# A change to a kernel

A Trainium2 kernel in Tile. Each change is traced through the code before it is run; then its result is given, and at the end why.

## The inputs

From the reference program:

~~~python
kernel_name = 'mk_gnn_resnorm_d1_gnn_128_8f17db'
def setup_inputs(seed: int = 0):
    np.random.seed(seed)
    _w = jnp.asarray
    def _rec_inputs():
        import jax
        import jax.numpy as jnp
        _gk = jax.random.key(seed)
        x = -0.0008691 + 1 * jax.random.normal(jax.random.fold_in(_gk, 1), (50000, 128), jnp.float32)
        _s = jax.random.randint(jax.random.fold_in(_gk, 2), (800000,), 0, 50000, jnp.int32)
        _d = jax.random.randint(jax.random.fold_in(_gk, 3), (800000,), 0, 50000, jnp.int32)
        _loop = jnp.arange(50000, dtype=jnp.int32)
        src = jnp.concatenate([_s, _d, _loop])
        dst = jnp.concatenate([_d, _s, _loop])
        _o = jnp.argsort(dst, stable=True)
        src = src[_o]
        dst = dst[_o]
        edge_type_2 = jax.random.randint(jax.random.fold_in(_gk, 12), (1650000,), 0, 2, jnp.int32)
        return x, src, dst, edge_type_2
    x, src, dst, edge_type_2 = _rec_inputs()
    def _L0_gnn_setup():
        import jax, jax.numpy as jnp
        import numpy as np
        IN_DIM = 128
        OUT_DIM = 128
        N_NODES = 10000
        N_EDGES = 640000
        key = jax.random.key(seed)
        ks = jax.random.split(key, 9)
        X = jax.random.normal(ks[0], (N_NODES, IN_DIM), dtype=jnp.float32)
        edge_index = jax.random.randint(ks[1], (2, N_EDGES), 0, N_NODES, dtype=jnp.int64)
        edge_types = jax.random.randint(ks[2], (N_EDGES,), 0, 2, dtype=jnp.int64)
        s = 1.0 / np.sqrt(IN_DIM)
        W_data = jax.random.uniform(ks[3], (OUT_DIM, IN_DIM), minval=-s, maxval=s, dtype=jnp.float32)
        b_data = jax.random.uniform(ks[4], (OUT_DIM,), minval=-s, maxval=s, dtype=jnp.float32)
        W_control = jax.random.uniform(ks[5], (OUT_DIM, IN_DIM), minval=-s, maxval=s, dtype=jnp.float32)
        b_control = jax.random.uniform(ks[6], (OUT_DIM,), minval=-s, maxval=s, dtype=jnp.float32)
        W_self = jax.random.uniform(ks[7], (OUT_DIM, IN_DIM), minval=-s, maxval=s, dtype=jnp.float32)
        b_self = jax.random.uniform(ks[8], (OUT_DIM,), minval=-s, maxval=s, dtype=jnp.float32)
        return {'X': X, 'edge_index': edge_index, 'edge_types': edge_types, 'W_data': W_data, 'b_data': b_data, 'W_control': W_control, 'b_control': b_control, 'W_self': W_self, 'b_self': b_self}
    _L0_gnn_all = _L0_gnn_setup()
    _L0_gnn_in = {k: v for k, v in _L0_gnn_all.items() if k in ('W_data', 'b_data', 'W_control', 'b_control', 'W_self', 'b_self', )}
    del _L0_gnn_all
    return {
        "x": x,
        "src": src,
        "dst": dst,
        "edge_type_2": edge_type_2,
        "L0_gnn_W_data": _L0_gnn_in["W_data"],
        "L0_gnn_b_data": _L0_gnn_in["b_data"],
        "L0_gnn_W_control": _L0_gnn_in["W_control"],
        "L0_gnn_b_control": _L0_gnn_in["b_control"],
        "L0_gnn_W_self": _L0_gnn_in["W_self"],
        "L0_gnn_b_self": _L0_gnn_in["b_self"],
    }
~~~

## The kernel

This version passes the check below. Parts that the changes do not touch are left out, as marked.

~~~python
import numpy as np
from contextlib import ExitStack
from itertools import zip_longest
import concourse.bacc as bacc
import concourse.bass as bass
import concourse.tile as tile
from concourse import mybir
from concourse._compat import with_exitstack
from concourse.bass_utils import run_bass_kernel_spmd
from concourse.masks import make_identity
F32 = mybir.dt.float32
BF16 = mybir.dt.bfloat16
# ... lines 13 to 23 left out
E = 1650000
P = 128
# ... lines 26 to 28 left out
R = 12
W = 60
Q = 2
PASS = 6
B = 112
C = R * Q
F = 46
LATE = 10
FX = LATE + F
TURNS = (12, 12)
S = sum(TURNS)
# ... lines 40 to 42 left out
R1 = R + 1
C1 = Q * R1
SIZES = [P] * R
SIZE = sum(SIZES)
CE = Q * SIZE
BE = CE + Q * (F + S)
NBLK = 2 + (E + LATE - CE) // BE
REST = E + LATE - CE - (NBLK - 2) * BE
REST_ROWS = [min(n, max(0, REST - q * SIZE - sum(SIZES[:r]))) for q in range(Q) for r, n in enumerate(SIZES)]
RCH = sum(n > 0 for n in REST_ROWS)
assert len(SIZES) == R and sum(REST_ROWS) == REST
GB = 10
GROUPS = -(-NBLK // GB)
GC = GB * C1
AHEAD = 2
SLOTS = 10
RAHEAD = 5
LOOP = 2048.0
# ... lines 61 to 63 left out
NCH = CPP * P
# ... lines 65 to 72 left out
TBL = GROUPS * GB
GS = GB * Q
PAD = 16
SPAN = 8
WIDE = SPAN * B
WG = -(-NBLK // SPAN)
CLAMPED = "it was clamped to this"
def plain(b):
    return b == 0 or b >= NBLK - 1
def row_bcast(ap, n=P):
    return bass.AP(tensor=ap.tensor, offset=ap.offset, ap=[[0, n], *ap.ap])
def straight(ctx, tc, c, x, x_t, edges_t, edges_f, src_x, dst_first, first_p, out):
    nc = tc.nc
# ... lines 86 to 97 stand in the diff
    idx0 = keep.tile([P, C1], I32, name="idx0")
    nc.sync.dma_start(idx0, edges_t[:, :C1])
# ... lines 100 to 110 stand in the diff
    nc.gpsimd.affine_select(out=below, in_=ones_b, pattern=[[1, P]], compare_op=ALU.is_gt, fill=0.0,
                            base=0, channel_multiplier=-1)
    nc.vector.tensor_copy(num_ps, num)
    rank_no = keep.tile([P, FX], F32, name="rank_no")
    nc.vector.tensor_scalar(rank_no, num[:, :FX], -LOOP - LATE, None, op0=ALU.add)
    nc.vector.tensor_copy(rank_no_ps, rank_no)
    node_no = keep.tile([Q * FX, 2 * P], F32, name="node_no")
    nc.gpsimd.iota(node_no, pattern=[[1, 2 * P]], base=1, channel_multiplier=0,
                   allow_small_or_imprecise_dtypes=True)
    to_row = keep.tile([P, 2, P], BF16, name="to_row")
    nc.vector.memset(to_row, 0.0)
    for t in range(2):
        nc.vector.memset(to_row[:, t, t:t + 1], 1.0)
    bias = keep.tile([3, D], F32, name="bias")
    for i, b in enumerate((c["b_data"], c["b_ctrl"], c["b_self"])):
        nc.scalar.dma_start(bias[i:i + 1, :], row_bcast(b, 1))
    ones_f = keep.tile([P, 1], F32, name="ones_f")
    nc.vector.memset(ones_f, 1.0)
    runs = keep.tile([P, 4, PAD + GS + 1], F32, name="runs")
    nc.vector.memset(runs, 0.0)
    fills_f = keep.tile([P, 1], F32, name="fills_f")
    nc.vector.memset(fills_f, float(F))
    last_f = keep.tile([P, 1], F32, name="last_f")
    nc.vector.memset(last_f, float(COLS - 1))
    row_of = keep.tile([GB, 2, GB], BF16, name="row_of")
# ... lines 136 to 141 stand in the diff
    most = keep.tile([P, GROUPS], F32, name="most")
    one_g = {}
    def load_edges(g):
        t = eds.tile([1, GB * X], I32, name="one_g")
        nc.sync.dma_start(t, src_x[None, g * GB * X:(g + 1) * GB * X])
        one_g[g] = t
        t = eds.tile([P, 3, GB, C1], I32, name="sdt", bufs=1)
        nc.sync.dma_start(t.rearrange("p m b c -> p (m b c)"), edges_t[:, g * 3 * GC:(g + 1) * 3 * GC])
        f = eds.tile([GB, 3, Q * FX], I32, name="sdt_f", bufs=1)
        nc.sync.dma_start(f.rearrange("b m f -> b (m f)"), edges_f[g * GB:(g + 1) * GB, :])
        loads[g] = {n: t[:, m] for m, n in enumerate("sdt")} | {n + "f": f[:, m] for m, n in enumerate("sdt")}
# ... lines 153 to 159 left out
    nc.vector.memset(base[:, NBLK - 1:, :], float(N - B))
    before = keep.tile([P, BL, 1], F32, name="before")
    nc.vector.tensor_scalar(before, base, -1.0, None, op0=ALU.add)
    begin = keep.tile([P, BL, Q], F32, name="begin")
    nc.vector.tensor_tensor(begin, first_i, base.to_broadcast([P, BL, Q]), op=ALU.subtract)
    nc.vector.tensor_scalar(begin, begin, 0.0, float(B - W), op0=ALU.max, op1=ALU.min)
    two_p = keep.tile([GB, 2, Q * GROUPS], I32, name="two_p")
    nc.sync.dma_start(two_p, first_p.rearrange("b (m g) -> b m g", m=2))
    base_p = keep.tile([GB, Q * GROUPS], F32, name="base_p")
    nc.vector.tensor_scalar(base_p, two_p[:, 1, :], 0.0, float(N - B), op0=ALU.max, op1=ALU.min)
    begin_p = keep.tile([GB, Q * GROUPS], F32, name="begin_p")
    nc.vector.tensor_tensor(begin_p, two_p[:, 0, :], base_p, op=ALU.subtract)
    nc.vector.tensor_scalar(begin_p, begin_p, 0.0, float(B - W), op0=ALU.max, op1=ALU.min)
    nc.vector.tensor_tensor(begin_p, begin_p, base_p, op=ALU.add)
    nc.vector.tensor_tensor(begin, begin, base.to_broadcast([P, BL, Q]), op=ALU.add)
# ... lines 175 to 180 left out
    shift = keep.tile([1, NBLK], F32, name="shift")
    def block_numbers():
        nc.vector.memset(bases_f, float(N - B))
        nc.vector.tensor_copy(bases_f[:, :NBLK], base[0:1, :NBLK, 0])
        nc.vector.tensor_scalar(wide, first_of_span[:, :, 0:1].to_broadcast([1, WG, SPAN]), float(N - WIDE), None, op0=ALU.min)
        nc.vector.tensor_tensor(within, first_of_span, wide, op=ALU.subtract)
        nc.vector.tensor_tensor(at_i[:, :NBLK, :Q], begin[0:1, :NBLK, :], base[0:1, :NBLK].to_broadcast([1, NBLK, Q]),
                                op=ALU.subtract)
        nc.vector.tensor_scalar(at_i[:, :, 3], within.rearrange("o w s -> o (w s)"), 0.0, float(WIDE - B), op0=ALU.max, op1=ALU.min)
        nc.vector.tensor_scalar(base_i[:, :, 0], wide[:, :, 0], 4.0, None, op0=ALU.mult)
        nc.vector.tensor_scalar(base_i[:, :, 1:1 + SPAN], first_of_span, float(ROW), None, op0=ALU.mult)
        nc.vector.memset(shift, 0.0)
        nc.vector.tensor_tensor(shift[:, 1:], base[0:1, 1:NBLK, 0], base[0:1, :NBLK - 1, 0], op=ALU.subtract)
        nc.vector.tensor_scalar(at_i[:, :NBLK, 2], shift, 0.0, float(B), op0=ALU.max, op1=ALU.min)
# ... lines 195 to 201 left out
    def columns_of(d, t, first, name):
        nz = eds.tile(list(d.shape), F32, name="nz" + name, bufs=1)
        one = ones_f[:d.shape[0], :, None] if len(d.shape) == 3 else ones_f[:d.shape[0], :]
        nc.vector.scalar_tensor_tensor(nz, t, 0.0, one.to_broadcast(list(d.shape)), op0=ALU.not_equal, op1=ALU.mult)
        rel = eds.tile(list(d.shape), F32, name="rel" + name, bufs=1)
        for r, a, f in first(rel, d):
            nc.vector.tensor_tensor(r, a, f, op=ALU.subtract)
        col = eds.tile(list(d.shape), F32, name="col" + name, bufs=1 if name else 2)
        nc.vector.scalar_tensor_tensor(col, nz, float(W), rel, op0=ALU.mult, op1=ALU.add)
        return col, rel, nz
    def check(d, rel, at, name):
        chk = eds.tile(list(d.shape), F32, name="chk" + name, bufs=1)
        nc.vector.scalar_tensor_tensor(chk, d, float(DST_PAD), rel, op0=ALU.is_lt, op1=ALU.mult)
        axes = AX.XY if len(d.shape) == 3 else AX.X
        nc.vector.tensor_reduce(at[0], chk, axes, ALU.min)
        nc.vector.tensor_reduce(at[1], chk, axes, ALU.max)
    def packed(src, col):
        lim = eds.tile(list(col.shape), F32, name="lim", bufs=1)
        nc.vector.scalar_tensor_tensor(lim, col, 0.0, last_f[:, :, None].to_broadcast(list(col.shape)),
                                       op0=ALU.max, op1=ALU.min)
# ... lines 222 to 227 stand in the diff
        steps = "p b (q r) -> p b q r"
        def first_of(rel, d):
            yield (rel.rearrange(steps, r=R1), d.rearrange(steps, r=R1),
                   first[:, :, :, None].to_broadcast([P, GB, Q, R1]))
        def first_of_f(rel, d):
# ... lines 233 to 248 stand in the diff
        check(a["df"], rel_f, [stats[:GB, 1, m, g:g + 1] for m in range(2)], "_f")
        v = packed(a["s"], col)
        v_f = eds.tile([GB, 3, Q * FX], BF16, name="v_f")
        hi = eds.tile([GB, Q * FX], I32, name="hi", bufs=1)
        nc.vector.tensor_single_scalar(hi, a["sf"], COLS.bit_length() - 1, op=ALU.logical_shift_right)
        with nc.allow_low_precision(reason="whole numbers below 256 times a power of two"):
            nc.vector.scalar_tensor_tensor(v_f[:, 0, :], col_f, 0.0, last_f[:GB].to_broadcast([GB, Q * FX]),
                                           op0=ALU.max, op1=ALU.min)
            nc.vector.scalar_tensor_tensor(v_f[:, 1, :], hi, -float(COLS), a["sf"], op0=ALU.mult, op1=ALU.add)
            nc.vector.scalar_tensor_tensor(v_f[:, 2, :], v_f[:, 1, :], -1.0, a["sf"], op0=ALU.mult, op1=ALU.add)
        cb = eds.tile([P, GB, C1], F32, name="cb")
# ... lines 260 to 267 stand in the diff
        nc.vector.scalar_tensor_tensor(up[:, 0, PAD + 1:], rank[:, :, R], -1.0, fills_f.to_broadcast([P, GS]),
                                       op0=ALU.mult, op1=ALU.add)
        if g == 0:
            nc.vector.memset(up[:, 0, PAD:PAD + 1 + at], 0.0)
        else:
            nc.vector.tensor_tensor(up[:, 0, PAD:PAD + 1], late_g[g - 1][:, GS:], late_g[g - 1][:, GS:], op=ALU.max)
        by, i = 1, 0
        while by <= GS:
            nc.vector.tensor_tensor(up[:, 1 - i, PAD:], up[:, i, PAD:], up[:, i, PAD - by:PAD + GS + 1 - by], op=ALU.add)
            by, i = 2 * by, 1 - i
        total = up[:, i, PAD:]
        least, by, i = up[:, i, :], 1, 0
        while by <= GS:
            nc.vector.tensor_tensor(low[:, i, PAD:], least[:, PAD:], least[:, PAD - by:PAD + GS + 1 - by], op=ALU.min)
            least, by, i = low[:, i, :], 2 * by, 1 - i
        late = eds.tile([P, GS + 1], F32, name="late")
# ... lines 284 to 286 left out
            nc.vector.tensor_reduce(most[:, g:g + 1], late[:, at + 1:n + 1], AX.X, ALU.max)
        else:
            nc.vector.memset(most[:, g:g + 1], 0.0)
        of_step = rk.rearrange("p b (q r) -> p (b q) r", r=R1)
        nc.vector.tensor_tensor(of_step, of_step, late[:, :GS, None].to_broadcast([P, GS, R1]), op=ALU.subtract)
        stay = eds.tile([P, GB, C1], F32, name="stay")
        nc.vector.scalar_tensor_tensor(stay, rk, F - LOOP, v, op0=ALU.is_ge, op1=ALU.mult)
        col_g[g], rk_g[g], stay_g[g], cb_g[g], vp_g[g] = col, rk, stay, cb, v_f
        if g == GROUPS - 1:
            idxs[NBLK - 1] = a["s"][:, NBLK - 1 - g * GB, :]
    def spread(b):
# ... lines 298 to 312 stand in the diff
                                rank_no_ps[:, None, :].to_broadcast([P, C1, FX]), op=ALU.is_equal)
        new = fil.tile([P, C1, FX], F32, name="new", bufs=1)
        nc.vector.tensor_tensor(new.rearrange("p (q r) f -> p q r f", r=R1), m.rearrange("p (q r) f -> p q r f", r=R1),
                                vf.rearrange("p (q f) -> p q f", f=FX)[:, :, None, :].to_broadcast([P, Q, R1, FX]),
                                op=ALU.mult)
        v = fil.tile([P, C1], F32, name="v_new")
        nc.vector.tensor_reduce(v, new, AX.X, ALU.add)
        vi = fil.tile([P, C1], I32, name="vi")
        nc.vector.tensor_tensor(vi, v, stay_g[g][:, i, :], op=ALU.add)
        idx = fil.tile([P, C1], I32, name="idx", bufs=RAHEAD + 2)
        nc.vector.tensor_single_scalar(idx, vi, COLS.bit_length() - 1, op=ALU.logical_shift_right)
        nc.vector.scalar_tensor_tensor(col_g[g][:, i, :], idx, -float(COLS), vi, op0=ALU.mult, op1=ALU.add)
# ... lines 325 to 331 stand in the diff
    def left_out_columns(b):
        if not plain(b):
            pc = sums_at[b % 2]
            nc.tensor.matmul(pc, bys.pop(b).rearrange("p q f -> p (q f)"), ones_b[:, 0:1], start=True, stop=True)
            pcs[b] = pc
    def left_out_matrix(b):
        if not plain(b):
            z = fil.tile([Q * FX, 2, P], BF16, name="z", bufs=RAHEAD + 1)
            at = fil.tile([Q * FX, 1], F32, name="at")
            nc.vector.tensor_copy(at, pcs.pop(b))
            nc.vector.tensor_scalar(z.rearrange("p t n -> p (t n)"), node_no, at, None, op0=ALU.is_equal)
            zs[b] = z
    def left_out_numbers(b):
        if not plain(b):
            z = zs.pop(b)
            pl = ps_l.tile([P, 3, P], F32, name="pl")
            nc.tensor.matmul(pl[:, :2, :].rearrange("p t n -> p (t n)"), ones_b[:Q * FX, :],
                             z.rearrange("p t n -> p (t n)"), start=True, stop=True)
            for t in range(2):
                nc.tensor.matmul(pl[:, 2, :], to_row[:Q * FX, t, :], z[:, t, :], start=t == 0, stop=t == 1)
            pls[b] = pl
    def left_out_rows(b):
        if not plain(b):
            rows = pls[b][:, :2, :B]
            nc.vector.tensor_tensor(rows, rows, xTs[b][:, None, :].to_broadcast([P, 2, B]), op=ALU.mult)
    def chunks_of(b, q):
        n = RCH if b == NBLK - 1 else C if b < NBLK else 0
        return range(q * R, max(q * R, min((q + 1) * R, n)))
    def column(k):
        return k // R * R1 + k % R
    def steps_of(b):
        return [q for q in range(Q) if len(chunks_of(b, q))]
    def passes_of(b):
        of = 2 if b == NBLK - 1 else PASS
        for p in range(C // of):
            q = p * of // R
            yield q, [k for k in chunks_of(b, q) if k // of == p]
# ... lines 369 to 371 left out
    x_t_bytes = x_t.bitcast(U8)
    out_bytes = out.rearrange("n d -> (n d)").bitcast(U8)
    wides, places = {}, {}
    def window(b):
        if b % SPAN:
            return
        n = min(SPAN, NBLK - b)
        w = b // SPAN
        _, regs = nc.values_load_multi_w_load_instructions(
            base_i[0:1, w, :1 + n], engines=[SP], min_val=0, max_val=(N - B) * ROW,
            skip_runtime_bounds_check_because=CLAMPED)
# ... lines 383 to 389 stand in the diff
        _, regs = nc.values_load_multi_w_load_instructions(
            at_i[0:1, b, :], engines=[DVE], min_val=0, max_val=WIDE - B, skip_runtime_bounds_check_because=CLAMPED)
        tops = [B - W] * Q + [B, WIDE - B]
        places[b] = [nc.s_assert_within(r, 0, top, skip_runtime_bounds_check_because=CLAMPED)
                     for r, top in zip(regs, tops)]
        xT = stp.tile([P, B], F32, name="xT", bufs=5)
        nc.vector.tensor_copy(xT, wides[b // SPAN][:, bass.ds(places[b][3], B)])
        xTs[b] = xT
    def onehot(b):
        g, i = divmod(b, GB)
        oh = ohp.tile([P, C1, 2 * W], F32, name="oh")
        nc.vector.tensor_tensor(oh, col_g[g][:, i, :, None].to_broadcast([P, C1, 2 * W]),
                                num_ps[:, None, :].to_broadcast([P, C1, 2 * W]), op=ALU.is_equal)
        ohs[b] = oh
    def counts(b):
        cnt = ohp.tile([P, Q, 2 * W], BF16, name="cnt")
        with nc.allow_low_precision(reason="whole numbers up to R1"):
            nc.vector.tensor_reduce(cnt, ohs[b].rearrange("p (q r) w -> p q w r", r=R1), AX.X, ALU.add)
        cnts[b] = cnt
    ROW_SLOTS = AHEAD + 2
# ... lines 410 to 412 left out
    def offsets(b):
        if not plain(b):
            g, i = divmod(b, GB)
            ats[b] = stp.tile([1, X], I32, name="at_x", bufs=AHEAD + 2)
            nc.vector.tensor_scalar(ats[b], one_g[g][:, i * X:(i + 1) * X], float(ROW), None, op0=ALU.mult)
    def part_of(n, part):
        return -(-n * part // (4 * LOADS)) * 4 if part < LOADS else n
    def single_rows(b, part):
        if part == 0:
            ys[b] = stp.tile([S, Q, D], F32, name="yx", bufs=ROW_SLOTS)
# ... lines 423 to 430 left out
        for pair in zip_longest(*both):
            for dma, sem, q, k, at, row in filter(None, pair):
                copy = dma.dma_start(ys[b][at + k:at + k + 1, q, :].bitcast(U8), x_bytes[:, bass.ds(row, ROW)])
                copy.then_inc(sem, 16)
                tc.no_tile_sem_insts.add(copy.ins.name)
# ... lines 436 to 445 left out
    def gathers(b, ks):
# ... lines 447 to 449 left out
        for k in ks:
            r = REST_ROWS[k] if b == NBLK - 1 else SIZES[k % R]
# ... lines 452 to 455 left out
            tc.no_tile_sem_insts.add(copy.ins.name)
            tc.add_to_no_dep_group(f"rows{b}_{ks[0]}", copy.ins)
        seen[i] += 16 * len(ks)
        wait = nc.tensor.wait_ge(landed[i], seen[i])
        tc.declare_fence(wait.ins, group=f"rows{b}_{ks[0]}")
        return y
    def products(b, q, ks):
        y = gathers(b, ks)
        of_step = chunks_of(b, q)
        if ks[0] == of_step[0]:
            accs[b, q] = ps.tile([P, 3, W], F32, name="acc")
        acc = accs[b, q]
        for k in ks:
            r = REST_ROWS[k] if b == NBLK - 1 else SIZES[k % R]
            nc.tensor.matmul(acc[:, :2, :].rearrange("p t w -> p (t w)"), y[:r, k % PASS, :], ohs[b][:r, column(k), :],
                             start=k == of_step[0], stop=plain(b) and k == of_step[-1])
        if ks[-1] == of_step[-1]:
            if not plain(b):
                if q == 0:
                    rows_fetched(b)
                nc.tensor.matmul(acc[:, :2, :].rearrange("p t w -> p (t w)"), ys[b][:, q, :],
                                 ohs[b][:S, q * R1 + R, :], start=False, stop=True)
            for t in range(2):
                nc.tensor.matmul(acc[:, 2, :], to_row[:, t, :], cnts[b][:, q, t * W:(t + 1) * W],
                                 start=t == 0, stop=t == 1)
    def add(b, q):
        part = sums[b % RING][:, :, bass.ds(places[b][q], W)]
        nc.vector.tensor_tensor(part, accs.pop((b, q)), part, op=ALU.add)
    def begin_sums(b):
        part = sums[b % RING][:, :, :B]
        if b == 0:
            return
        old = sums[(b - 1) % RING][:, :, bass.ds(places[b][2], B)]
        if plain(b):
            nc.vector.tensor_copy(part, old)
        else:
            nc.vector.tensor_tensor(part, pls.pop(b)[:, :, :B], old, op=ALU.add)
    def own_part(b):
        both = ps_o.tile([B, 2, D], F32, name="po")
        po, xT = both[:, 0, :], xTs.pop(b)
        nc.tensor.transpose(both[:, 1, :], xT, c["ident"])
        nc.tensor.matmul(po, xT, c["wselfT"], start=True, stop=False)
        pos[b] = both
    def layer(b):
        if b not in pos:
            own_part(b)
        a = sums[b % RING]
        po = pos[b][:, 0, :]
        nc.tensor.matmul(po, a[0:3, 2, :B], bias, start=False, stop=False)
        for t in range(2):
            nc.tensor.matmul(po, a[:, t, :B], c["wmsgT"][:, t * D:(t + 1) * D], start=False, stop=t == 1)
    def moments(b):
        h = stp.tile([B, D], F32, name="h", bufs=4)
        po = pos.pop(b)
        nc.vector.tensor_copy(h, po[:, 1, :])
        nc.vector.scalar_tensor_tensor(h, po[:, 0, :], 0.0, h, op0=ALU.max, op1=ALU.add)
        st = stp.tile([B, 6], F32, name="st")
        nc.vector.bn_stats(st, h)
        bs = together(b)
        if b == bs[0]:
            mvs[b] = stp.tile([B, 2, 2], F32, name="mv")
        mv = mvs[bs[0]][:, b - bs[0], :]
        nc.vector.bn_aggr(mv, st)
        hs[b] = h
    def together(b):
        return range(b, b + 1) if b == NBLK - 1 else range(b // 2 * 2, min(b // 2 * 2 + 2, NBLK - 1))
    def pair(b):
        return together(b) if b == together(b)[-1] else ()
    def root(bs):
        sd = stp.tile([B, 2], F32, name="sd")
        nc.scalar.activation(sd[:, :len(bs)], mvs[bs[0]][:, :len(bs), 1], AF.Sqrt, bias=c["eps"][:B, :])
        sds[bs[0]] = sd
    def store(bs):
        mv = mvs.pop(bs[0])
        rstd = stp.tile([B, 2], F32, name="rstd")
        nc.vector.reciprocal(rstd[:, :len(bs)], sds.pop(bs[0])[:, :len(bs)])
        for i, b in enumerate(bs):
            o = stp.tile([B, D], F32, name="o", bufs=4)
            nc.vector.tensor_scalar(o, hs.pop(b), mv[:, i, 0:1], rstd[:, i:i + 1], op0=ALU.subtract, op1=ALU.mult)
            os_[b] = o
    def store_rows(b):
        rows = out_bytes[bass.ds(bases.pop(b), B * ROW)].rearrange("(p e) -> p e", e=ROW)
        nc.sync.dma_start(rows, os_.pop(b).bitcast(U8))
    def find_bad():
# ... lines 540 to 549 left out
        nc.vector.tensor_scalar(bad[:, 1:2], mm[:, 1:2], float(W), None, op0=ALU.is_ge)
        gap = keep.tile([1, 5], F32, name="gap")
        nc.vector.tensor_reduce(gap[:, 3:4], within.rearrange("o w s -> o (w s)")[:, :NBLK], AX.X, ALU.min)
        nc.vector.tensor_reduce(gap[:, 4:5], within.rearrange("o w s -> o (w s)")[:, :NBLK], AX.X, ALU.max)
        nc.vector.tensor_scalar(gap[:, 3:4], gap[:, 3:4], 0.0, None, op0=ALU.is_lt)
        nc.vector.tensor_scalar(gap[:, 4:5], gap[:, 4:5], float(WIDE - B), None, op0=ALU.is_gt)
        nc.vector.tensor_reduce(gap[:, 0:1], shift, AX.X, ALU.min)
        nc.vector.tensor_reduce(gap[:, 1:2], shift, AX.X, ALU.max)
        nc.vector.tensor_scalar(gap[:, 0:1], gap[:, 0:1], 0.0, None, op0=ALU.is_lt)
        nc.vector.tensor_scalar(gap[:, 1:2], gap[:, 1:2], float(B), None, op0=ALU.is_gt)
        pb = ps_o.tile([B, 2, D], F32, name="po")[:, 0, :]
        nc.tensor.matmul(pb[:3, 0:1], bad, ones, start=True, stop=True)
        both = keep.tile([3, 1], F32, name="both")
        nc.vector.tensor_copy(both, pb[:3, 0:1])
        pc = ps_o.tile([B, 2, D], F32, name="po")[:, 0, :]
        nc.tensor.matmul(pc[:1, 0:1], both, ones[:3, 0:1], start=True, stop=True)
        nc.vector.tensor_copy(gap[:, 2:3], pc[:1, 0:1])
# ... lines 567 to 572 stand in the diff
    block_numbers()
    for b in range(1, AHEAD + 1):
        offsets(b)
# ... lines 576 to 584 stand in the diff
    for b in range(1, AHEAD):
        onehot(b)
# ... lines 587 to 603 stand in the diff
        if i == 0 and g + 1 < GROUPS:
# ... lines 605 to 669 stand in the diff
    store(pair(b))
    store_rows(b)
def general(ctx, tc, c, x, src, dst, etype, out):
    nc = tc.nc
    ident, eps, wmsgT, wselfT = c["ident"], c["eps"], c["wmsgT"], c["wselfT"]
    const = ctx.enter_context(tc.tile_pool(name="gen", bufs=1))
    dram = ctx.enter_context(tc.tile_pool(name="dram", bufs=1, space=bass.MemoryType.DRAM))
    table = dram.tile([N, 2 * D], F32, name="table")
    cext = dram.tile([2, NCH], F32, name="cext")
    bounds = dram.tile([2, QB * P], I32, name="bounds")
    node = const.tile([P, NB], F32, name="node")
# ... lines 681 to 693 left out
    with tc.tile_pool(name="tab", bufs=2) as tab, \
            tc.tile_pool(name="rng", bufs=2) as rng, \
            tc.tile_pool(name="rng1", bufs=1) as rng1, \
            tc.tile_pool(name="tab_ps", bufs=2, space=bass.MemoryType.PSUM) as tab_ps:
# ... lines 698 to 711 left out
        nc.vector.tensor_scalar(hi, lo, float(NB), None, op0=ALU.add)
        PIECES = 8
        W = NCH // PIECES
        part_f = rng1.tile([P, QB, PIECES], F32, name="part_f")
        part_l = rng1.tile([P, QB, PIECES], F32, name="part_l")
        for i in range(PIECES):
            ext = rng.tile([P, 2, W], F32, name="ext")
            for m in range(2):
                nc.scalar.dma_start(ext[:, m, :], row_bcast(cext[m, i * W:(i + 1) * W]))
            num_f = rng.tile([P, W], F32, name="num_f")
            nc.gpsimd.iota(num_f, pattern=[[1, W]], base=i * W - int(BIG), channel_multiplier=0,
                           allow_small_or_imprecise_dtypes=True)
            num_l = rng.tile([P, W], F32, name="num_l")
            nc.gpsimd.iota(num_l, pattern=[[1, W]], base=i * W + 1, channel_multiplier=0,
                           allow_small_or_imprecise_dtypes=True)
            for q in range(QB):
                s_f = rng.tile([P, W], F32, name="s_f")
                nc.vector.scalar_tensor_tensor(s_f, ext[:, 1, :], lo[:, q:q + 1], num_f,
                                               op0=ALU.is_ge, op1=ALU.mult)
                nc.vector.tensor_reduce(part_f[:, q, i:i + 1], s_f, AX.X, ALU.min)
                s_l = rng.tile([P, W], F32, name="s_l")
                nc.vector.scalar_tensor_tensor(s_l, ext[:, 0, :], hi[:, q:q + 1], num_l,
                                               op0=ALU.is_lt, op1=ALU.mult)
# ... lines 735 to 739 left out
        nc.vector.tensor_scalar(fl_i[:, 0, :], fl[:, 0, :], BIG, None, op0=ALU.add)
# ... lines 741 to 751 left out
        def messages(x_sb, y_sb, np_, js):
            for j0 in range(0, js, 2):
# ... lines 754 to 759 left out
                py = tab_ps.tile([P, 2, 2 * D], F32, name="py")
                for j in range(n):
                    nc.tensor.matmul(py[:np_, j, :], xT[:, j, :np_], wmsgT, start=True, stop=True)
                    nc.vector.tensor_tensor(y_sb[:np_, j0 + j, :], py[:np_, j, :],
                                            bmsg[:np_].rearrange("p t d -> p (t d)"), op=ALU.add)
# ... lines 765 to 776 left out
    grp = ctx.enter_context(tc.tile_pool(name="grp", bufs=2))
    idxp = ctx.enter_context(tc.tile_pool(name="idxp", bufs=G))
    ohp = ctx.enter_context(tc.tile_pool(name="ohp", bufs=2))
    gat = ctx.enter_context(tc.tile_pool(name="gat", bufs=2 * U))
    ps = ctx.enter_context(tc.tile_pool(name="ps", bufs=2, space=bass.MemoryType.PSUM))
    ps_t = ctx.enter_context(tc.tile_pool(name="ps_t", bufs=2, space=bass.MemoryType.PSUM))
    CHUNK_OK = "the search for it gives no other number"
    def unit(first, lo_col, acc_ps, started):
# ... lines 785 to 792 left out
        nc.vector.scalar_tensor_tensor(idx, s, 2.0, ctl, op0=ALU.mult, op1=ALU.add)
        rel = idxp.tile([P, U], F32, name="rel")
        nc.vector.tensor_scalar(rel, d, lo_col, None, op0=ALU.subtract)
        oh = ohp.tile([P, U, NB], F32, name="oh")
        nc.vector.tensor_tensor(oh, rel[:, :, None].to_broadcast([P, U, NB]),
                                node[:, None, :].to_broadcast([P, U, NB]), op=ALU.is_equal)
# ... lines 799 to 804 left out
    with tc.For_i(0, BGROUPS, 1) as g:
# ... lines 806 to 810 left out
        for j in range(G):
# ... lines 812 to 820 left out
            nc.vector.tensor_tensor(acc[:, j, :], pa, bself[:NB, :], op=ALU.add)
        most = nc.values_load(most_t[0:1, bass.ds(g, 1)], min_val=-NCH, max_val=NCH,
                              skip_runtime_bounds_check_because=CHUNK_OK)
        with tc.If(most > U):
            with tc.For_i(0, G, 1) as j:
# ... lines 826 to 832 left out
                with tc.For_i(f + U, e, U) as c:
# ... lines 834 to 836 left out
                    nc.vector.tensor_tensor(acc[:, bass.ds(j, 1), :], acc[:, bass.ds(j, 1), :],
                                            pr[:, None, :], op=ALU.add)
        h = grp.tile([NB, G, D], F32, name="h")
        nc.vector.scalar_tensor_tensor(h, acc, 0.0, x_g, op0=ALU.max, op1=ALU.add)
# ... lines 841 to 850 left out
        for j in range(G):
            nc.vector.tensor_scalar(o[:, j, :], h[:, j, :], mv[:, j, 0:1], rstd[:, j:j + 1],
                                    op0=ALU.subtract, op1=ALU.mult)
        nc.sync.dma_start(out[bass.ds(g * (G * NB), G * NB), :].rearrange("(j p) d -> p j d", p=NB), o)
@with_exitstack
def gnn_resnorm(
    ctx: ExitStack,
# ... lines 858 to 875 left out
):
    nc = tc.nc
    const = ctx.enter_context(tc.tile_pool(name="const", bufs=1))
# ... lines 879 to 885 left out
    with tc.tile_pool(name="wts_ps", bufs=3, space=bass.MemoryType.PSUM) as wts_ps:
# ... lines 887 to 904 left out
def kernel(**inputs):
    arrays = {k: np.ascontiguousarray(inputs[k], dtype=np.float32) for k in _FLOATS}
    lists, fillers = [], []
    for k, pad in (("src", 0), ("dst", DST_PAD), ("edge_type_2", 0)):
        a = np.asarray(inputs[k], dtype=np.int32)
        arrays[k] = np.pad(a, (0, EPAD - E), constant_values=pad)
        end = CE + (NBLK - 2) * BE - LATE
# ... lines 912 to 914 left out
        steps = rest.reshape(TBL - 1, Q, SIZE + S + F)
        cols = np.full((TBL, Q, R1, P), pad, np.int32)
        for r, n in enumerate(SIZES):
            at = sum(SIZES[:r])
            cols[0, :, r, :n] = a[:CE].reshape(Q, SIZE)[:, at:at + n]
            cols[1:, :, r, :n] = steps[:, :, at:at + n]
            cols[NBLK - 1, :, r, :n] = rest[NBLK - 2, :CE].reshape(Q, SIZE)[:, at:at + n]
        cols[1:NBLK - 1, :, R, :S] = steps[:NBLK - 2, :, SIZE:SIZE + S]
        fills = np.full((TBL * Q, FX), pad, np.int32)
        own = steps[:NBLK - 2, :, SIZE + S:].reshape((NBLK - 2) * Q, F)
        fills[Q:(NBLK - 1) * Q, LATE:] = own
        fills[Q + 1:(NBLK - 1) * Q, :LATE] = own[:-1, F - LATE:]
        ones = np.full((TBL, X), pad, np.int32)
        single = steps[:, :, SIZE:SIZE + S]
# ... lines 929 to 931 left out
        firsts.reshape(-1)[Q + 1:(NBLK - 1) * Q] = fills[Q + 1:(NBLK - 1) * Q, 0]
        lists.append(cols.reshape(TBL * C1, P).T.reshape(P, GROUPS, GC))
        fillers.append(fills.reshape(TBL, Q * FX))
        if k == "src":
            arrays["src_x"] = ones.reshape(-1)
        if k == "dst":
            arrays["dst_first"] = firsts.reshape(-1)
            both = np.stack([firsts, np.repeat(firsts[:, :1], Q, 1)]).reshape(2, GROUPS, GB, Q)
            arrays["first_p"] = np.ascontiguousarray(both.transpose(2, 0, 3, 1).reshape(GB, 2 * Q * GROUPS))
    arrays["edges_t"] = np.ascontiguousarray(np.stack(lists, axis=2).reshape(P, GROUPS * 3 * GC))
# ... lines 942 to 954 left out
~~~

## The check

Each version is built for the chip and then run in the instruction-level simulator with its race detector on. The run must end, and the outputs must be finite and agree with the reference within bounds. A version can fail by a data race, a semaphore race, a deadlock, NaN or inf, wrong values, a read of memory that it has not written, or a refusal by the build. The simulator fills memory that was never written with NaN and refuses most reads of bytes that still belong to an earlier tile. Tile gives a tile its slot at its first write; tiles of one tag take their slots in the order in which the code first writes them, while other ready work may be reordered; a deadlock over slots is found when the kernel is built.

## Change 1, to the kernel above

~~~diff
--- before.py
+++ after.py
@@ -86,12 +86,11 @@
     keep = ctx.enter_context(tc.tile_pool(name="keep", bufs=1))
     keep_ps = ctx.enter_context(tc.tile_pool(name="keep_ps", bufs=1, space=bass.MemoryType.PSUM))
     eds = ctx.enter_context(tc.tile_pool(name="eds", bufs=2))
-    ohp = ctx.enter_context(tc.tile_pool(name="ohp", bufs=AHEAD + 1))
+    ohp = ctx.enter_context(tc.tile_pool(name="ohp", bufs=AHEAD + 2))
     gat = ctx.enter_context(tc.tile_pool(name="gat", bufs=SLOTS))
     fil = ctx.enter_context(tc.tile_pool(name="fil", bufs=2))
     stp = ctx.enter_context(tc.tile_pool(name="stp", bufs=3))
     ps = ctx.enter_context(tc.tile_pool(name="ps", bufs=4, space=bass.MemoryType.PSUM))
-    ps_r = ctx.enter_context(tc.tile_pool(name="ps_r", bufs=1, space=bass.MemoryType.PSUM))
     ps_l = ctx.enter_context(tc.tile_pool(name="ps_l", bufs=1, space=bass.MemoryType.PSUM))
     ps_o = ctx.enter_context(tc.tile_pool(name="ps_o", bufs=1, space=bass.MemoryType.PSUM))
     ctx.enter_context(tc.manual_schedule())
@@ -100,11 +99,12 @@
     num = keep.tile([P, 2 * W], F32, name="num")
     nc.gpsimd.iota(num, pattern=[[1, 2 * W]], base=0, channel_multiplier=0,
                    allow_small_or_imprecise_dtypes=True)
-    FILL = Q * FX + C1
-    small = keep_ps.tile([P, 2 * W + FX + 2 * FILL + 2], F32, name="small")
-    num_ps, rank_no_ps = small[:, :2 * W], small[:, 2 * W:2 * W + FX]
-    lists = [small[:, 2 * W + FX + i * FILL:][:, :FILL] for i in range(2)]
-    sums_at = [small[:Q * FX, 2 * W + FX + 2 * FILL + i:][:, :1] for i in range(2)]
+    fixed = keep_ps.tile([P, 2 * W + FX + 2 * C1], F32, name="fixed")
+    num_ps, rank_no_ps = fixed[:, :2 * W], fixed[:, 2 * W:2 * W + FX]
+    olds = [fixed[:, 2 * W + FX + i * C1:][:, :C1] for i in range(2)]
+    made_ps = keep_ps.tile([P, Q * FX + GS * (R + 1) + 2], F32, name="made")
+    vf_ps, rank = made_ps[:, :Q * FX], made_ps[:, Q * FX:Q * FX + GS * (R + 1)].rearrange("p (s r) -> p s r", r=R + 1)
+    sums_at = [made_ps[:Q * FX, Q * FX + GS * (R + 1) + i:][:, :1] for i in range(2)]
     ones_b = keep.tile([P, P], BF16, name="ones_b")
     nc.vector.memset(ones_b, 1.0)
     below = keep.tile([P, P], BF16, name="below")
@@ -136,6 +136,7 @@
     nc.vector.tensor_copy(row_of[:, 0, :], c["ident"][:GB, :GB])
     nc.vector.tensor_scalar(row_of[:, 1, :], c["ident"][:GB, :GB], float(COLS), None, op0=ALU.mult)
     loads = {}
+    hs_g = {}
     col_g, rk_g, stay_g, cb_g, vp_g, late_g = {}, {}, {}, {}, {}, {}
     stats = keep.tile([P, 2, 2, GROUPS], F32, name="stats")
     nc.vector.memset(stats, 0.0)
@@ -222,6 +223,20 @@
         v = eds.tile(list(col.shape), F32, name="v")
         nc.vector.scalar_tensor_tensor(v, src, float(COLS), lim, op0=ALU.mult, op1=ALU.add)
         return v
+    def loops(g):
+        a = loads[g]
+        steps = "p b (q r) -> p b q r"
+        h = eds.tile([P, GB, Q, R1], BF16, name="h_loop", bufs=1)
+        nc.vector.memset(h, 0.0)
+        nc.vector.tensor_tensor(h[:, :, :, :R], a["s"].rearrange(steps, r=R1)[:, :, :, :R],
+                                a["d"].rearrange(steps, r=R1)[:, :, :, :R], op=ALU.is_equal)
+        hs_g[g] = h.rearrange("p b q r -> p (b q) r")
+    def ranks(g):
+        hs_ = hs_g[g]
+        nc.tensor.matmul(rank, below, hs_, start=True, stop=False)
+        for r in range(R):
+            nc.tensor.matmul(rank[:, :, r + 1:], ones_b, hs_[:, :, r:r + 1].to_broadcast([P, GB * Q, R - r]),
+                             start=False, stop=r == R - 1)
     def columns(g):
         a = loads.pop(g)
         first = begin[:, g * GB:(g + 1) * GB, :]
@@ -233,16 +248,7 @@
             each = "b (q f) -> b q f"
             yield (rel.rearrange(each, f=FX), d.rearrange(each, f=FX),
                    begin_p.rearrange("b (q g) -> b q g", q=Q)[:, :, g:g + 1].to_broadcast([GB, Q, FX]))
-        h = eds.tile([P, GB, Q, R1], BF16, name="h_loop", bufs=1)
-        nc.vector.memset(h, 0.0)
-        nc.vector.tensor_tensor(h[:, :, :, :R], a["s"].rearrange(steps, r=R1)[:, :, :, :R],
-                                a["d"].rearrange(steps, r=R1)[:, :, :, :R], op=ALU.is_equal)
-        rank = ps_r.tile([P, GB * Q, R1], F32, name="rank")
-        hs_ = h.rearrange("p b q r -> p (b q) r")
-        nc.tensor.matmul(rank, below, hs_, start=True, stop=False)
-        for r in range(R):
-            nc.tensor.matmul(rank[:, :, r + 1:], ones_b, hs_[:, :, r:r + 1].to_broadcast([P, GB * Q, R - r]),
-                             start=False, stop=r == R - 1)
+        hs_ = hs_g.pop(g)
         col, rel, nz = columns_of(a["d"], a["t"], first_of, "")
         check(a["d"], rel, [stats[:, 0, m, g:g + 1] for m in range(2)], "")
         col_f, rel_f, _ = columns_of(a["df"], a["tf"], first_of_f, "_f")
@@ -260,8 +266,8 @@
         nc.vector.scalar_tensor_tensor(cb, nz, float(P), a["d"], op0=ALU.mult, op1=ALU.add)
         nc.vector.tensor_tensor(cb, cb, before[:, g * GB:(g + 1) * GB, :].to_broadcast([P, GB, C1]), op=ALU.subtract)
         rk = eds.tile([P, GB, C1], F32, name="rk")
-        nc.vector.scalar_tensor_tensor(rk.rearrange("p b c -> p (b c)"), h.rearrange("p b q r -> p (b q r)"), -LOOP,
-                                       rank.rearrange("p s r -> p (s r)"), op0=ALU.mult, op1=ALU.add)
+        nc.vector.scalar_tensor_tensor(rk.rearrange("p b (q r) -> p (b q) r", r=R1), hs_, -LOOP, rank,
+                                       op0=ALU.mult, op1=ALU.add)
         at = Q if g == 0 else 0
         n = (min((g + 1) * GB, NBLK - 1) - g * GB) * Q
         up, low = runs[:, :2], runs[:, 2:]
@@ -298,15 +304,13 @@
         if plain(b):
             return
         g, i = divmod(b, GB)
-        vf = lists[b % 2][:, :Q * FX]
         for m in range(3):
-            nc.tensor.matmul(vf, row_of[:, min(m, 1), i:i + 1].to_broadcast([GB, P]), vp_g[g][:, m, :], start=m == 0, stop=m == 2)
+            nc.tensor.matmul(vf_ps, row_of[:, min(m, 1), i:i + 1].to_broadcast([GB, P]), vp_g[g][:, m, :], start=m == 0, stop=m == 2)
     def fill(b):
         if plain(b):
             return
         g, i = divmod(b, GB)
-        two = lists[b % 2]
-        vf, cb = two[:, :Q * FX], two[:, Q * FX:]
+        vf, cb = vf_ps, olds[b % 2]
         nc.vector.tensor_copy(cb, cb_g[g][:, i, :])
         m = fil.tile([P, C1, FX], F32, name="m", bufs=1)
         nc.vector.tensor_tensor(m, rk_g[g][:, i, :, None].to_broadcast([P, C1, FX]),
@@ -325,7 +329,7 @@
         idxs[b] = idx
         old = fil.tile([P, C1, FX], F32, name="old", bufs=1)
         nc.vector.tensor_tensor(old, m, cb[:, :, None].to_broadcast([P, C1, FX]), op=ALU.mult)
-        by = fil.tile([P, Q, FX], BF16, name="by")
+        by = fil.tile([P, Q, FX], BF16, name="by", bufs=4)
         with nc.allow_low_precision(reason="whole numbers below 256, one of them not 0"):
             nc.vector.tensor_reduce(by, old.rearrange("p (q r) f -> p q f r", r=R1), AX.X, ALU.add)
         bys[b] = by
@@ -383,7 +387,7 @@
         for i in range(n):
             bases[b + i] = regs[1 + i]
         at = nc.s_assert_within(regs[0], 0, (N - WIDE) * 4, skip_runtime_bounds_check_because=CLAMPED)
-        xw = stp.tile([P, WIDE], F32, name="xw")
+        xw = stp.tile([P, WIDE], F32, name="xw", bufs=2)
         nc.sync.dma_start(xw.bitcast(U8), x_t_bytes[:, bass.ds(at, 4 * WIDE)])
         wides[w] = xw
     def positions(b):
@@ -567,6 +571,8 @@
         total = keep.tile([1, 1], F32, name="total")
         nc.vector.tensor_reduce(total, gap, AX.X, ALU.add)
         nc.vector.tensor_copy(c["bad"], total)
+    loops(0)
+    ranks(0)
     columns(0)
     spread(1)
     fill(1)
@@ -576,9 +582,6 @@
     window(0)
     onehot(0)
     counts(0)
-    left_out_columns(1)
-    left_out_matrix(1)
-    positions(0)
     clear_sums()
     spread(2)
     fill(2)
@@ -587,17 +590,11 @@
         counts(b)
         for part in range(LOADS):
             single_rows(b, part)
-    made, fresh = 2, [2]
-    ready = []
-    for b in range(NBLK):
+    made, fresh = 2, [1, 2]
+    late_pcs, ready = [], []
+    for b in range(NBLK - 1):
         if b == NBLK - 2:
             find_bad()
-        if b == NBLK - 1:
-            if pair(b - 2):
-                store(pair(b - 2))
-                ready.extend(pair(b - 2))
-            while ready:
-                store_rows(ready.pop(0))
         if b + 3 < NBLK:
             window(b + 3)
         g, i = divmod(b, GB)
@@ -605,65 +602,82 @@
             load_edges(g + 1)
         due, fresh = fresh, range(made + 1, min(b + RAHEAD, made + (2 if b > GB // 2 else 1), NBLK - 1) + 1)
         made += len(fresh)
-        for f in fresh:
-            spread(f)
-        if b > 0:
-            add(b - 1, steps_of(b - 1)[-1])
-        begin_sums(b)
-        if b == NBLK - 1:
-            layer(b - 1)
-            moments(b - 1)
-            root(pair(b - 1))
-            own_part(b)
-            store(pair(b - 1))
-            for done in pair(b - 1):
-                store_rows(done)
-            for step, ks in passes_of(b):
-                if ks:
-                    products(b, step, ks)
-                    if step not in steps_of(b)[-1:] and ks[-1] == chunks_of(b, step)[-1]:
-                        add(b, step)
-            break
         offsets(b + AHEAD + 1)
         if b + AHEAD < NBLK:
             onehot(b + AHEAD)
             counts(b + AHEAD)
-        last = steps_of(b)[-1:]
+        if i == GB // 2 - 2 and g + 1 < GROUPS:
+            loops(g + 1)
+        for f in fresh:
+            spread(f)
+            fill(f)
         for q, (step, ks) in enumerate(passes_of(b)):
             if ks:
                 products(b, step, ks)
-            if q == 0:
+            if q == 1 and b > 0:
+                if b > 1:
+                    layer(b - 2)
+                left_out_numbers(b - 1)
+            if q == 2:
+                for f in late_pcs:
+                    left_out_matrix(f)
                 for f in due:
                     left_out_columns(f)
-                for f in fresh:
-                    fill(f)
-            if q == 1 and b > 0:
-                layer(b - 1)
-            if q == 1:
-                left_out_numbers(b + 1)
-            if ks and step not in last and ks[-1] == chunks_of(b, step)[-1]:
-                add(b, step)
-            if q == 1 and b > 0:
-                moments(b - 1)
-            if q == 1:
-                for f in due:
-                    left_out_matrix(f)
-            if q == 1 and b + 1 < NBLK:
-                positions(b + 1)
-                left_out_rows(b + 1)
-            if q == 2 and i == GB // 2 - 1 and g + 1 < GROUPS:
-                columns(g + 1)
-            if q == 1 and b > 1 and pair(b - 2):
-                store(pair(b - 2))
-                ready.extend(pair(b - 2))
+                late_pcs = due
+                if i == GB // 2 - 2 and g + 1 < GROUPS:
+                    ranks(g + 1)
+            if q == 2 and b > 0:
+                positions(b - 1)
+                left_out_rows(b - 1)
+                begin_sums(b - 1)
+                for step in steps_of(b - 1):
+                    add(b - 1, step)
+                if b > 1:
+                    moments(b - 2)
+                if b > 2 and pair(b - 3):
+                    store(pair(b - 3))
+                    ready.extend(pair(b - 3))
+                if b > 1 and pair(b - 2):
+                    root(pair(b - 2))
+                if i == GB // 2 - 1 and g + 1 < GROUPS:
+                    columns(g + 1)
             if q < LOADS and not plain(b + AHEAD):
                 single_rows(b + AHEAD, q)
-            if q == 3 and b > 0 and pair(b - 1):
-                root(pair(b - 1))
             if q == 3 and ready:
                 store_rows(ready.pop(0))
     b = NBLK - 1
-    add(b, steps_of(b)[-1])
+    layer(b - 2)
+    left_out_numbers(b - 1)
+    positions(b - 1)
+    left_out_rows(b - 1)
+    begin_sums(b - 1)
+    for step in steps_of(b - 1):
+        add(b - 1, step)
+    moments(b - 2)
+    if pair(b - 3):
+        store(pair(b - 3))
+        ready.extend(pair(b - 3))
+    if pair(b - 2):
+        root(pair(b - 2))
+    layer(b - 1)
+    if pair(b - 2):
+        store(pair(b - 2))
+        ready.extend(pair(b - 2))
+    while ready:
+        store_rows(ready.pop(0))
+    positions(b)
+    begin_sums(b)
+    moments(b - 1)
+    root(pair(b - 1))
+    own_part(b)
+    store(pair(b - 1))
+    for done in pair(b - 1):
+        store_rows(done)
+    for step, ks in passes_of(b):
+        if ks:
+            products(b, step, ks)
+            if ks[-1] == chunks_of(b, step)[-1]:
+                add(b, step)
     layer(b)
     moments(b)
     root(pair(b))
~~~

### Trace

1. The hunks, in order.
- Pools: `ohp` goes from 3 to 4 slots; the PSUM pool `ps_r` is removed.
- `small` becomes two persistent PSUM tiles: `fixed` (`num_ps`, `rank_no_ps`, `olds`) and `made` (`vf_ps`, `rank`, `sums_at`).
- `hs_g` is a new dictionary.
- `loops(g)` and `ranks(g)` are split out of `columns`; `rank` now lives in `made`.
- `rk` is written through 3-D views.
- `spread` writes the single `vf_ps`; `fill` reads it and `olds[b % 2]`.
- `by` gets 4 slots, `xw` gets 2 instead of 3.
- The prologue gains `loops(0)`, `ranks(0)` and loses `left_out_columns(1)`, `left_out_matrix(1)`, `positions(0)`.
- The loop delays `positions`, `left_out_rows`, `begin_sums`, both `add` to trip b+1, `layer` and `moments` to b+2, `store` to b+3; the last block becomes an epilogue.

2. Constants. SIZE = 1536, CE = 3072, BE = 3072 + 2·70 = 3212, NBLK = 2 + 1646938 // 3212 = 514, REST = 2394, RCH = 19, GROUPS = 52, GS = 20, C1 = 26, FX = 56. Each ordinary block has passes q = 0..3, with steps 0, 0, 1, 1.

3. PSUM space. `fixed` has 120 + 56 + 52 = 228 columns, `made` has 112 + 260 + 2 = 374 columns, each under 512. Banks: 2 + `ps` 4 + `ps_l` 1 + `ps_o` 1 = 8, the same total as before.

4. Can groups sharing the bank of `made` spoil each other? The Trainium skill, "PSUM — Partial Sum Buffer", states that a first matmul clears the written-bits of the whole bank, not the data. `ranks` issues its 13 matmuls without interruption, `spread` its three, and `left_out_columns` one with `start=True, stop=True`; no group starts inside another. The data of `rank`, written at i = 3, survives the later starts until `columns(g + 1)` reads it at i = 4, and Tile orders the different engines on one bank. The broadcast operand and the `rank[:, :, r + 1:]` output keep their shapes, 20 × (12 − r).

5. Single `vf_ps`. Every site has `spread(f)` directly followed by `fill(f)`, so each fill reads its own values. `fresh` runs: b=0 {3}, b=1..5 {4}..{8}, b=6 {9,10}, b=7 {11,12}, then b+5. Block 10 is first filled at b=6, after `columns(1)` at b=4. Later, block 10(g+1) is filled at i = 5, after `columns` at i = 4. The dictionaries hold what is asked for.

6. The two `sums_at` columns. At q = 2 the matrices for `late_pcs` are made before the columns for `due`. b=0: columns 1, 2 (slots 1, 0). b=1: matrices 1, 2, then column 3. b=7: matrix 8, columns 9, 10. b=8: matrices 9, 10, columns 11, 12. No column is overwritten before its `tensor_copy(at, ...)`. At b=507 `fresh` is {512}, its matrix is made at b=509, before use. `z` for block f is made at b = f−3 and read at b = f+1, so five are live among six slots. `by` has at most four live, at b=7 (9 to 12), matching `bufs=4`.

7. `acc` slots. Trip b takes two and frees those of b−1 at its q = 2, so four are live at most, which `ps` holds. The slot for `acc(b+1, 0)` is freed by `add(b - 1, 0)`, earlier in program order.

8. `po`, one slot. `layer(b - 2)` at q = 1 allocates it through `own_part`, and `moments(b - 2)` at q = 2 frees it. At b = 512, `find_bad` takes and reads its two `po` tiles at the top, after `moments(509)` of the trip before. In the epilogue `layer(511)`, `moments(511)`, `layer(512)`, `moments(512)`, `own_part(513)` alternate properly.

9. `xw` with two slots. `window(b + 3)` loads window w at trip 8w−3. Window w−2 was last read by `positions(8w − 9)` at trip 8w−8, so its slot is free. The same call loads the registers `bases`; stores now lag one trip more, and the register budget is not printed.

10. Is `xTs[b]` written before `left_out_rows(b)` reads it? The order `positions(b - 1)`, `left_out_rows(b - 1)` gives that. But `left_out_numbers(b - 1)` at q = 1 needs `zs[b-1]`: at b=2 it pops `zs[1]`, made at b=1, and at b=1 block 0 is plain. `pl` is freed by `begin_sums(b - 1)` in the same trip, so one slot serves.

11. The `sums` ring. Per block the order is unchanged: `begin_sums(b-1)`, both `add`, and `layer(b-1)` one trip later at q = 1. `layer(b - 2)` precedes `begin_sums(b - 1)` now; before, `begin_sums(b)` preceded `layer(b - 1)`. No more ring entries are live at once than before. `RING` and `clear_sums` are left out.

12. `h` and `o`, four slots each. `h` is made at b+2; the pair (2k, 2k+1) is stored at b = 2k+4 after `moments(2k+2)`, so three are live. `o` drains one per trip from `ready`, two arriving every second trip. In the epilogue: at b=512 the pair (508, 509) is stored and 508 goes out; `pair(510)` is empty, `pair(511)` is (510, 511), so `o` has 509, 510, 511 live. `together(512)` is `range(512, 513)`, so `pair(512)` is {512}. `root` precedes each `store`.

13. Tags with one slot in `eds`. `load_edges(g + 1)` at i = 0 takes `sdt` after `columns(g)` finished with it; `loops` reads it at i = 3, `columns` at i = 4. `h_loop` is freed by the `rk` line of the earlier `columns`. `loops(0)` reads `loads[0]`, as `columns(0)` did at the same place.

14. Do vector and tensor queues wait in a cycle? In trip b the vector `fill(f)` waits on `spread(f)`, which sits on the tensor queue before `products(b)`, behind only instructions of earlier trips and, where `fresh` holds two blocks, the `spread` of the first. `onehot(b + 2)` takes a slot of four, freed by `products(b - 2)`. With all slot releases earlier in program order than the next first write, program order is itself a valid schedule. The hand-counted semaphores in `gathers`, `single_rows` and `rows_fetched` keep their calls and order; part of their bodies is left out. `idx` has seven slots and at most six live, b to b+5.

15. The prologue's `onehot(1)` reads the column that `fill(1)` rewrote. In the loop `onehot(b + 2)` precedes the fills of the trip: b=0 needs block 2, filled in the prologue; b=1 needs 3, filled at b=0; b=5 needs 7, filled at b=4. Each is ready. SBUF gains one `oh` slot of 12,480 bytes and loses one `xw` slot of 3,584; the total cannot be formed from the printed lines.

16. Weighing. No printed line shows a fault certain on every schedule. The riskiest new access is `rank` sharing a bank with `vf_ps` and `sums_at`, closed by the uninterrupted matmul groups and by starts clearing only bits. What remains possible is a refusal for SBUF or registers, or an effect of the unprinted ring. The version is expected to pass.

Verdict before the run: it passes the check (chance of passing: 72 in 100).

### Result

The version passed the check. It also gave the right result on a Trainium2 chip.

## Why change 1 passed

A near version deadlocked:

~~~text
DeadlockException: Deadlock detected!
Tile y_3715 (needed by I-3718, InstDMACopy from kernel.py::456) is waiting for a slot of tag 'y' (without tag= or offset=, a tile's tag is its name) of pool 'gat' (bufs=10); all of that tag's slots are held by y_2806, y_2880, y_3054, y_3095, y_3151, y_3206, y_3380, y_3421, y_3486, y_3541.
Tile by_2529 (needed by I-2530, InstTensorReduce from kernel.py::334) is waiting for a slot of tag 'by' (without tag= or offset=, a tile's tag is its name) of pool 'fil' (bufs=2); all of that tag's slots are held by by_2185, by_2510.
If the tiles on a line above must be live at the same time, raise bufs= for their tag or give some of them another tag.
[cut]
~~~

From that version to this one:

~~~diff
--- before.py
+++ after.py
@@ -330,5 +330,5 @@
         old = fil.tile([P, C1, FX], F32, name="old", bufs=1)
         nc.vector.tensor_tensor(old, m, cb[:, :, None].to_broadcast([P, C1, FX]), op=ALU.mult)
-        by = fil.tile([P, Q, FX], BF16, name="by")
+        by = fil.tile([P, Q, FX], BF16, name="by", bufs=4)
         with nc.allow_low_precision(reason="whole numbers below 256, one of them not 0"):
             nc.vector.tensor_reduce(by, old.rearrange("p (q r) f -> p q f r", r=R1), AX.X, ALU.add)
~~~

The likeliest break was the slot count of `by`. The change moves `left_out_columns(1)` out of the prologue, starts with `made, fresh = 2, [1, 2]`, and runs `fill(f)` at the top of a trip, before the `q == 2` block in which `left_out_columns(f)` reads `bys.pop(b)` for the previous trip's `fresh`. Trip 0 therefore holds blocks 1, 2 and 3, and trip 7 holds 9, 10, 11 and 12. The line `by = fil.tile([P, Q, FX], BF16, name="by", bufs=4)` covers that peak exactly.

The rule is Tile's: a tile takes its slot at its first write and keeps it until its last access; the message states the remedy for tiles live together. The near version inherits `bufs=2` from pool `fil`. Its `tensor_reduce` I-2530 waits for a slot for `by_2529`, while `by_2185` and `by_2510` hold both. `by_2510` and `by_2529` are only 19 numbers apart, the length of one `spread` and one `fill`, so they are two fills of one trip. That points to trip 6, the first trip with two fills: block 10 waits while blocks 8 and 9 hold the slots. The reader that would free a slot, `left_out_columns(8)`, writes the bank of `made` after `left_out_matrix(7)` has read it, and Tile orders two engines on one bank. That vector copy is written after the stalled reduce, which likely closes the cycle. The wait for a `y` slot is likely a consequence. The earlier kernel managed with two slots because `left_out_columns` for `due` ran before `fill`. The build found the deadlock, so no program reached a chip.

The trace in hindsight. The forecast was right. Step 6 decided it: four live `by` tiles at b=7 against `bufs=4`. It did not note that three tiles are already live at trip 0 and at trip 6; the numbering in the message points to trip 6 as the place where two slots fail. Step 6's "made at b = f−3" holds only from block 12 on, where `fill(f)` runs at f−5, columns at f−4 and the matrix at f−3; earlier blocks are made later than that, blocks 1 and 2 both at b=1. Its count of five live `z` tiles is one too many: `left_out_numbers(b - 1)` reads at q = 1, before the matrix for b+3 is made at q = 2, so four are live. Step 15's SBUF count leaves out the fourth `cnt` slot of 480 bytes and the two new `by` slots of 224 bytes each. Step 4's "clears the written-bits of the whole bank" omits that only the quadrants written are cleared. Steps 9, 11, 14 and 15 rested on left-out lines: registers, `RING`, the hand-counted semaphores, the SBUF total. The build and both runs settle those for these inputs.

To carry over. When a change moves a tile's producer ahead of the reader of the previous trip's tiles, or drops a reader from the prologue, recount the live tiles of that tag at trip 0 and at the trips that produce two, and compare with `bufs`.
